# A change to a kernel

A Trainium2 kernel in raw Bass. Each change is traced through the code before it is run; then its result is given, and at the end why.

## The inputs

From the reference program:

~~~python
kernel_name = 'mk_sandwich_d2_jaxref_r4_b7c72c'
~~~

The reference program's inputs, by name, type and shape:

~~~text
L0_attn_x: float32 [8, 512, 512]
L0_ffn_factors: float32 [8, 512, 512]
L0_ffn_bias: float32 [512]
L1_attn_norm_scale: float32 [512]
L1_attn_split_scale: float32 [512]
L1_attn_Wq: float32 [512, 512]
L1_attn_Wk: float32 [128, 512]
L1_attn_Wv: float32 [128, 512]
L1_attn_Wo: float32 [512, 512]
L1_ffn_gate_w: float32 [1408, 512]
L1_ffn_up_w: float32 [1408, 512]
L1_ffn_down_w: float32 [512, 1408]
L1_ffn_gate_s: float32 [1408]
L1_ffn_up_s: float32 [1408]
L1_ffn_down_s: float32 [512]
~~~

## The kernel

This version passes the check below. Parts that the changes do not touch are left out, as marked.

~~~python
from contextlib import ExitStack
import concourse.bass as bass
from concourse import mybir
P = 128
B = 8
N = 512
T = N // P
HEADS = 8
GROUPS = 2
DH = 64
HPG = HEADS // GROUPS
INTER = 1408
# ... lines 13 to 26 left out
def rows_of(dram, b):
    if isinstance(b, int):
        return dram[b, :, :].rearrange("(t p) n -> p t n", p=P)
    return dram[bass.ds(b, 1), :, :].rearrange("a (t p) n -> p (a t) n", p=P)
def blocks_of(row):
    return row.rearrange("p (t c) -> p t c", t=T)
def products(nc, out, pairs):
    for n, (lhsT, rhs) in enumerate(pairs):
        last = nc.tensor.matmul(out, lhsT, rhs, start=(n == 0), stop=(n == len(pairs) - 1))
# ... lines 36 to 88 left out
def attention_and_map(nc, s, resident, x_in, xt_in, factors, bias, x_out, attention_buffers, following):
    if True:
# ... lines 91 to 138 left out
        x_loaded, xt_loaded = sem("x_loaded"), [sem("xt_loaded0"), sem("xt_loaded1")]
# ... lines 140 to 167 left out
        s.mixed_stored, s.first_map = stored, Shared()
# ... lines 169 to 176 left out
        def _(sp):
            def load_x(b):
                sp.dma_start(s.x[:, b * T:(b + 1) * T, :], rows_of(x_in, b)).then_inc(x_loaded, 16)
            def load_half(b, h):
                if b > 0:
                    sp.wait_ge(xtl_ready, (b - 1) * T + 2 * h + 2)
                sp.dma_start(xt[:, 2 * h:2 * h + 2, :],
                             rows_of(xt_in, b)[:, 2 * h:2 * h + 2, :]).then_inc(xt_loaded[h], 16)
            for t in range(T):
                sp.dma_start(s.x[:, t, :], rows_of(x_in, 0)[:, t, :]).then_inc(first_x_loaded[t], 16)
            for b in range(B):
                if b < B - 1:
                    if b > 0:
                        sp.wait_ge(x_loaded, b * 16)
                    else:
                        sp.wait_ge(first_x_loaded[T - 1], 16)
                    load_x(b + 1)
                for h in range(2):
                    load_half(b, h)
                if b == 0:
                    sp.dma_start(s.factor_sum[:, :, :], rows_of(factors, 0)).then_inc(factor_loaded, 16)
# ... lines 198 to 200 left out
            for b in range(B - 1):
                sp.wait_ge(m_added, (b + 1) * T)
                sp.dma_start(rows_of(x_out, b), s.x[:, b * T:(b + 1) * T, :]).then_inc(stored[b], 16)
# ... lines 204 to 206 left out
            def store_last():
                sp.wait_ge(m_added, B * T)
                sp.dma_start(rows_of(x_out, B - 1), s.x[:, (B - 1) * T:, :]).then_inc(stored[B - 1], 16)
            rest.store_last = store_last
        @block.gpsimd
        def _(pool):
            def scales_of(b):
                pool.wait_ge(stats, b + 1)
                nc.gpsimd.tensor_scalar(raw_eps[:, b % T, :], mv[:, :, 1], EPS, EPS, ALU.add, ALU.mult)
                row_scales(nc, s, pool, mv, ve[:, :], rs[:, :], shift[:, :], s.minus_half[:, :],
                           pool_step, b * 2).then_inc(scales, 1)
# ... lines 218 to 242 left out
            def add_factor(b):
# ... lines 244 to 247 left out
                nc.gpsimd.dma_start(s.factor_sum[:, :, :], rows_of(factors, b),
# ... lines 249 to 263 left out
            scales_of(0)
            scaled_x(0, range(T))
            def body(b, p, first, last):
# ... lines 267 to 273 left out
                if first:
                    scales_of(b + 1)
# ... lines 276 to 278 left out
                elif not first:
                    scales_of(b + 1)
# ... lines 281 to 467 left out
        def _(dve):
            def tile_stats(b, t):
                if b == 0:
                    dve.wait_ge(first_x_loaded[t], 16)
                elif t == 0:
                    dve.wait_ge(x_loaded, b * 16)
# ... lines 474 to 476 left out
            def stats_of(b):
                if b > 0:
                    dve.wait_ge(scaled_ready, b * T)
                    dve.wait_ge(scales, b)
                dve.wait_ge(own_bn, b + 1)
                for t in range(T):
                    last = nc.vector.bn_aggr(mv[:, t, :], bn[:, t, :])
                last.then_inc(stats, 1)
# ... lines 485 to 563 left out
            stats_of(0)
            for t in range(T):
                lo_of_xn(0, 0, t)
            def body(b, p, first, last):
# ... lines 568 to 577 left out
                if first:
                    tile_stats(b + 1, 3)
                    stats_of(b + 1)
# ... lines 581 to 587 left out
                elif not first:
                    tile_stats(b + 1, 3)
                    stats_of(b + 1)
# ... lines 591 to 752 left out
                turn(b, p, 0, first)
                scores(b, p, 3, first)
                turn(b, p, 1, first)
                if not first:
                    contexts(b - 1, 1 - p, 2)
                if last:
                    turn(b, p, 2, first)
                    turn(b, p, 3, first)
                if not first:
                    contexts(b - 1, 1 - p, 3)
            def map_turn(b, p, t):
                pe.wait_ge(m_xn_ready, b * T + t + 1)
                if b == 0 and t < 2:
                    pe.wait_ge(exp_ready, B * T - 1 + t)
                else:
                    pe.wait_ge(m_lo_ready, b * T + t - 1)
                for k in range(T):
                    last = nc.tensor.transpose(m_turned[t % 2][:, block_at(k)], m_xn[p][:, t, block_at(k)],
                                               s.identity[:, :])
                last.then_inc(m_turn_ready, 1)
            def mixes(b, p, t):
                if t == 0:
                    if b == 0:
                        pe.wait_ge(weights, 2)
                    pe.wait_ge(m_lo_ready, (b + 1) * T)
                if b == 0 and t >= 2:
                    pe.wait_ge(ctx_normed, (B - 1) * T + t - 1)
                if b > 0:
                    pe.wait_ge(mixed_ready, (b - 1) * T + t + 1)
                products(nc, mix[t][:, :],
                         [(l[p][:, k, block_at(t)], r[:, k, :])
                          for k in range(T) for l, r in ((m_xth, mh), (m_xtl, mh), (m_xth, ml))]).then_inc(mix_ready, 1)
            written_out(body)
            map_turn(0, 0, 0)
            map_turn(0, 0, 1)
            contexts(B - 1, (B - 1) % 2, 0)
            map_turn(0, 0, 2)
            contexts(B - 1, (B - 1) % 2, 1)
            map_turn(0, 0, 3)
            contexts(B - 1, (B - 1) % 2, 2)
            contexts(B - 1, (B - 1) % 2, 3)
            for b in range(1, B):
                for t in range(T):
                    map_turn(b, b % 2, t)
                    mixes(b - 1, 1 - b % 2, t)
            rest.mixes = mixes
def prepare(nc, s):
    s.identity = s.stack.enter_context(nc.sbuf_tensor("identity", [P, P], F32))
    s.minus_half = s.stack.enter_context(nc.sbuf_tensor("minus_half", [P, T], F32))
    s.minus_one = s.stack.enter_context(nc.sbuf_tensor("minus_one", [P, T], F32))
    s.eps_rms = s.stack.enter_context(nc.sbuf_tensor("eps_rms", [P, T], F32))
    s.waits_passed = s.stack.enter_context(nc.semaphore("waits_passed"))
    zeroed = s.stack.enter_context(nc.semaphore("identity_zeroed"))
    with nc.Block() as block:
        @block.gpsimd
        def _(pool):
            nc.gpsimd.memset(s.minus_half[:, :], -0.5)
            nc.gpsimd.memset(s.minus_one[:, :], -1.0)
            nc.gpsimd.memset(s.eps_rms[:, :], EPS_RMS)
            nc.gpsimd.memset(s.identity[:, :], 0.0).then_inc(zeroed, 1)
            pool.wait_ge(zeroed, 1)
            nc.gpsimd.affine_select(out=s.identity[:, :], in_=s.identity[:, :], compare_op=ALU.not_equal,
                                    fill=1.0, base=0, pattern=[[-1, P]], channel_multiplier=1)
HALF = (slice(0, DH), slice(DH, P))
UNITS = HEADS * T
TURN_LAG = 4
OUT_LAG = 9
SUM_LAG = OUT_LAG + 2
# ... lines 821 to 828 stand in the diff
LAST_MAP = (0, 1, 2, 3)
OUTPUT_WEIGHTS = (14, 16, 18, 20)
def side_schedule():
    shares, end = [], {}
    waiting = [(name, 1 if name[0] == "h" or name == "v" else 3 * T) for name in NAMES]
    at = room = 0
    for u in range(UNITS):
        shares.append([])
        room = min(room, 0) + (SHARE_BESIDE_OUT if (u - OUT_LAG) % T < 2 else SHARE if u < 6 * T else SHARE_AT_END)
        while waiting and room >= 0.5:
            name, count = waiting[0]
            cost = 2 if name[0] == "h" or name == "v" else 1
            i = NAMES.index(name)
            earliest = [end[n] + (2 if n[0] == "w" else 3) for n in NAMES[max(i - 2, 0):max(i - 1, 0)] if n in end]
            earliest += {"wo0": [CONVERT[-1] - UNITS + 2], "k": [end.get("h3", 0) + 3],
                         "h0": [H[0] + 2], "h1": [H[1] + 2], "h2": [H[2] + 2], "h3": [H[3] + 2]}.get(name, [])
            if at == 0 and earliest and max(earliest) > u:
                break
            step = min(count - at, max(1, int(room / cost + 0.5)))
            shares[u].append((name, at, at + step, at + step == count))
            room -= step * cost
            at += step
            if at == count:
                end[name] = u
                waiting.pop(0)
                at = 0
    assert not waiting
    return shares, end
SHARES, END = side_schedule()
AHEAD = len(SPLIT) - len(OWN)
WO = [END[f"wo{t}"] for t in range(T)]
RESIDUAL = [at - 1 for at in WO]
NORM = [WO[1] + 4, WO[1] + 5, WO[3] + 4, WO[3] + 5]
ADD = [at + 1 for at in NORM]
LAG = {"vt": 1}
assert max(END[name] + LAG.get(name, 2) for name in SPLIT) < UNITS
def side_at(b, name):
    return side_use(b, name) % 2
def side_use(b, name):
    if isinstance(b, int) and b <= 0:
        return AHEAD + b * len(SPLIT) + SPLIT.index(name)
    j = NAMES.index(name)
    if isinstance(b, int) and b >= B - 1 and name[0] == "w":
        missing = [n for n in NAMES[:j] if n in SPLIT and (b == B or n not in OWN)]
        j -= len(missing) + (AHEAD if b == B else 0)
    return b * len(NAMES) + (AHEAD - T + j)
def side_split(b, name):
    return b * len(SPLIT) + (AHEAD + SPLIT.index(name) + 1)
def side_works(u, first, last, drain):
    return [w for w in SHARES[u] if side_runs(w[0], first, last, drain)]
def side_done(u, first, last, drain, lag):
    return [name for name in NAMES if END[name] + min(lag, LAG.get(name, lag)) == u
            and side_runs(name, first, last, drain)]
def side_runs(name, first, last, drain):
    if name[0] == "w":
        return not first
    return not drain and (not last or name in OWN)
def attention_fetch(nc, s, stack, norm_scale, split_scale, wq_t, wk_t, wv_t, wo_t, x_in):
    def sb(name, shape):
        return stack.enter_context(nc.sbuf_tensor("g_" + name, shape, F32, side="right"))
    s.prob = sb("prob", [P, T, N])
    s.total = sb("total", [P, T, N])
    s.out_sum = sb("out_sum", [P, T, N])
    s.feature = sb("feature", [P, 4, T])
    s.raw_k, s.raw_v = blocks_of(s.out_sum[:, 0, :]), blocks_of(s.out_sum[:, 1, :])
    s.w_loaded = s.stack.enter_context(nc.semaphore("a1_w_loaded"))
    s.x_first_loaded = s.stack.enter_context(nc.semaphore("a1_x_first_loaded"))
    def fetch(sp, when):
# ... lines 897 to 902 left out
        else:
            sp.dma_start(s.x_pair[:, 0, :, :], rows_of(x_in, 0)).then_inc(s.x_first_loaded, 16)
# ... lines 905 to 911 left out
    g.wkh, g.wkl = sb("wkh", [P, T, KV], F32R), sb("wkl", [P, T, KV], F32R)
    g.wvh, g.wvl = sb("wvh", [P, T, KV], F32R), sb("wvl", [P, T, KV], F32R)
    g.hth, g.htl = sb("hth", [P, T, N], F32R), sb("htl", [P, T, N], F32R)
    g.res = sb("res", [P, T, N])
    g.oh, g.ol = sb("oh", [P, T, N], F32R), sb("ol", [P, T, N], F32R)
    g.h, g.xn = sb("h", [P, 2, N]), sb("xn", [P, 2, N])
    g.kh, g.kl = sb("kh", [P, 2, GROUPS, N], F32R), sb("kl", [P, 2, GROUPS, N], F32R)
    g.v = sb("v", [P, 2, T, GROUPS, 2 * DH], F32R)
    g.q = sb("q", [P, HEADS, N], F32R)
    g.pth, g.ptl = sb("pth", [P, 2, T, N], F32R), sb("ptl", [P, 2, T, N], F32R)
    g.woh, g.wol = sb("woh", [P, T, N], F32R), sb("wol", [P, T, N], F32R)
    g.v_lo_part = sb("v_lo_part", [DH, 2, N])
    g.v_turned = sb("v_turned", [P, N])
    g.var, g.power, g.exponents = sb("var", [P, 2, T]), sb("power", [P, 2, T]), sb("exponents", [P, 2, T])
    g.shift = sb("shift", [P, T])
    g.kept = sb("kept", [P, 2, 2, T])
    g.rms, g.inv_rms = sb("rms", [P, T]), sb("inv_rms", [P, T])
    g.hs, g.hshift = sb("hs", [P, T]), sb("hshift", [P, T])
    g.obn, g.omv = sb("obn", [P, T, 6]), sb("omv", [P, T, 2])
    g.ove, g.ors, g.oshift = sb("ove", [P, T]), sb("ors", [P, T]), sb("oshift", [P, T])
    g.neg_max, g.row_sum, g.inv_sum = sb("neg_max", [P, 4]), sb("row_sum", [P, 4]), sb("inv_sum", [P, 4])
    def sem(name):
        return s.stack.enter_context(nc.semaphore("a1_" + name))
    g.features_ready, g.wq_hi, g.wq_lo = sem("features_ready"), sem("wq_hi"), sem("wq_lo")
    g.wkv_hi, g.wkv_lo = sem("wkv_hi"), sem("wkv_lo")
    g.wo_hi, g.wo_lo = sem("wo_hi"), sem("wo_lo")
    return g
def grouped_attention(nc, s, x_in, x_out, fetch, norm_in, following):
    if True:
        def sem(name):
            return s.stack.enter_context(nc.semaphore("a1_" + name))
        own, rest = s.g, s.first_map
        wqh, wql, wkh, wkl, wvh, wvl = own.wqh, own.wql, own.wkh, own.wkl, own.wvh, own.wvl
        woh, wol, hth, htl, res, h, q = own.woh, own.wol, own.hth, own.htl, own.res, own.h, own.q
        kh, kl, v, pth, ptl, oh, ol = own.kh, own.kl, own.v, own.pth, own.ptl, own.oh, own.ol
        v_lo_part, xn, v_turned = own.v_lo_part, own.xn, own.v_turned
        x, prob, total, out_sum, feature = s.x_pair, s.prob, s.total, s.out_sum, s.feature
        bn, mv = norm_in.bn, norm_in.mv
        var, power, exponents = own.var, own.power, own.exponents
        shift, kept, rms, inv_rms, hs, hshift = own.shift, own.kept, own.rms, own.inv_rms, own.hs, own.hshift
        obn, omv, ove, ors, oshift = own.obn, own.omv, own.ove, own.ors, own.oshift
        neg_max, row_sum, inv_sum = own.neg_max, own.row_sum, own.inv_sum
        score, turned, output, side = s.score, s.turned, s.output, s.side
        x_loaded = [s.x_first_loaded, sem("x_loaded1")]
        res_loaded, stored = sem("res_loaded"), sem("stored")
        s.attended_stored = stored
        own_bn, stats, pool_step, scales = norm_in.own_bn, norm_in.stats, sem("pool_step"), sem("scales")
        h_ready, kept_ready, exponents_set = sem("h_ready"), sem("kept_ready"), sem("exponents_set")
        side_ready, side_hi, side_free = sem("side_ready"), sem("side_hi"), sem("side_free")
        scored, max_ready, exp_ready = sem("scored"), sem("max_ready"), sem("exp_ready")
        inv_ready, prob_ready = sem("inv_ready"), sem("prob_ready")
        turn_ready, hi_ready, lo_ready = sem("turn_ready"), sem("hi_ready"), sem("lo_ready")
        out_ready, part_ready, sum_ready = sem("out_ready"), sem("part_ready"), sem("sum_ready")
        oh_ready, ol_ready, k_repeated = sem("oh_ready"), sem("ol_ready"), sem("k_repeated")
        xn_ready, total_ready = sem("xn_ready"), sem("total_ready")
        ostats, opool, oscales = sem("ostats"), sem("opool"), sem("oscales")
        normed_ready, added = sem("normed_ready"), sem("added")
        last_added = sem("last_added")
        block = s.block
        def is_first(b):
            return isinstance(b, int) and b == 0
        @block.sync
        def _(sp):
            def store(b):
                if isinstance(b, int) and b == B - 1:
                    sp.wait_ge(last_added, T)
                else:
# ... lines 979 to 990 stand in the diff
                if not first:
                    sp.wait_ge(stored, b * 16)
                    if b == 1:
                        sp.wait_ge(s.mixed_stored[5], 16)
                    sp.dma_start(res[:, :, :], rows_of(x_in, b - 1)).then_inc(res_loaded, 16)
                    if last:
                        sp.wait_ge(h_ready, B * T)
                        fetch(sp)
                if not last:
                    repeat_k(b, p)
                if not first:
                    store(b - 1)
            def repeat_k(b, p):
                sp.wait_ge(side_free, side_use(b, "k") + 1)
                for part in (kh, kl):
                    for g in range(GROUPS):
                        sp.dma_start(part[HALF[1 - g], 1 - p, g, :].bitcast(F32),
                                     part[HALF[g], 1 - p, g, :].bitcast(F32)).then_inc(k_repeated, 16)
            sp.sem_inc(stored, 16)
            written_out(body)
            sp.wait_ge(stored, B * 16)
            sp.dma_start(res[:, :, :], rows_of(x_in, B - 1)).then_inc(res_loaded, 16)
            store(B - 1)
        @block.gpsimd
        def _(pool):
            pool.sem_inc(added, T)
            pool.sem_inc(ol_ready, T)
            def scales_of(b, p, part):
                at = b * 6
                if part == 0:
                    if not is_first(b):
                        pool.wait_ge(h_ready, b * T)
                        pool.wait_ge(kept_ready, b)
                        if not isinstance(b, int):
                            pool.sem_inc(s.waits_passed, 1)
                    wait_alone(pool, s, stats, b + 1)
                    nc.gpsimd.tensor_scalar(var[:, 0, :], mv[:, :, 1], EPS, None, ALU.add)
                    nc.gpsimd.tensor_copy(var[:, 1, :], mv[:, :, 1])
                    nc.gpsimd.tensor_scalar(shift[:, :], mv[:, :, 0], -1.0, None, ALU.mult).then_inc(pool_step, 1)
                    pool.wait_ge(pool_step, at + 1)
                    nc.gpsimd.tensor_tensor(power[:, :, :], var[:, :, :], exponents[:, :, :],
                                            ALU.pow).then_inc(pool_step, 1)
                    pool.wait_ge(pool_step, at + 2)
                    nc.gpsimd.tensor_tensor(shift[:, :], shift[:, :], power[:, 0, :], ALU.mult)
                elif part == 1:
                    nc.gpsimd.tensor_tensor(rms[:, :], power[:, 1, :], power[:, 0, :], ALU.mult).then_inc(pool_step, 1)
                    pool.wait_ge(pool_step, at + 3)
                    nc.gpsimd.tensor_tensor(rms[:, :], rms[:, :], s.eps_rms[:, :], ALU.add).then_inc(pool_step, 1)
                    pool.wait_ge(pool_step, at + 4)
                    nc.gpsimd.tensor_tensor(inv_rms[:, :], rms[:, :], s.minus_one[:, :],
                                            ALU.pow).then_inc(pool_step, 1)
                    pool.wait_ge(pool_step, at + 5)
                    nc.gpsimd.tensor_tensor(hs[:, :], power[:, 0, :], inv_rms[:, :], ALU.mult).then_inc(pool_step, 1)
                    nc.gpsimd.tensor_tensor(hshift[:, :], shift[:, :], inv_rms[:, :],
                                            ALU.mult).then_inc(scales, 1)
            def keep_scales(b, p):
                if not isinstance(b, int) or b > 1:
                    pool.wait_ge(xn_ready, (b - 1) * T)
                wait_alone(pool, s, scales, b + 1)
                nc.gpsimd.tensor_copy(kept[:, p, 0, :], power[:, 0, :])
                nc.gpsimd.tensor_copy(kept[:, p, 1, :], shift[:, :]).then_inc(kept_ready, 1)
            def normalise(g, u):
                wait_alone(pool, s, inv_ready, g + 1)
                at = u % 4
                nc.gpsimd.tensor_scalar(prob[:, at, :], prob[:, at, :], inv_sum[:, at:at + 1],
                                        1.0, ALU.mult, ALU.mult).then_inc(prob_ready, 1)
            def lo_of_output(b, m):
                pool.wait_ge(oh_ready, b * T + m + 1)
                if b == 0 and m == 0:
                    pool.wait_ge(s.mixed_stored[B - 1], 16)
                nc.gpsimd.tensor_tensor(ol[:, m, :], out_sum[:, m, :], oh[:, m, :].bitcast(F32),
                                        ALU.subtract).then_inc(ol_ready, 1)
            def residual(b, p, t):
                if t == 0:
                    pool.wait_ge(res_loaded, b * 16 + 16)
                pool.wait_ge(total_ready, b * T + t + 1)
                wait_alone(pool, s, kept_ready, b + 1)
                nc.gpsimd.tensor_scalar(xn[:, t % 2, :], res[:, t, :], kept[:, p, 0, t:t + 1],
                                        kept[:, p, 1, t:t + 1], ALU.mult, ALU.add).then_inc(xn_ready, 1)
            def output_scales(b, i):
                half = slice(2 * i, 2 * i + 2)
                pool.wait_ge(ostats, 2 * b + i + 1)
                row_scales(nc, s, pool, omv[:, half, :], ove[:, half], ors[:, half], oshift[:, half],
                           s.minus_half[:, half], opool, b * 4 + i * 2).then_inc(oscales, 1)
            def add(b, t):
                pool.wait_ge(normed_ready, b * T + t + 1)
                nc.gpsimd.tensor_tensor(res[:, t, :], res[:, t, :], total[:, t, :],
                                        ALU.add).then_inc(added, 1)
            nc.gpsimd.memset(exponents[:, 0, :], -0.5)
            nc.gpsimd.memset(exponents[:, 1, :], 0.5).then_inc(exponents_set, 1)
            rest.pool_body(B - 2)
            pool.wait_ge(exponents_set, 1)
            for part in range(2):
                scales_of(0, 0, part)
            keep_scales(0, 0)
            rest.pool_body(B - 1)
            rest.pool_end()
            def output_weights_lo(k):
                pool.wait_ge(own.wo_hi, k + 1)
                nc.gpsimd.tensor_tensor(wol[:, k, :], total[:, k, :], woh[:, k, :].bitcast(F32),
                                        ALU.subtract).then_inc(own.wo_lo, 1)
            def step(b, p, u, first, last, drain):
                if u > 0 or not first:
                    if not drain or u == 0:
                        normalise(b * UNITS + u - 1, u + 3)
                if first and u - 1 in LAST_MAP:
                    rest.add(B - 1, LAST_MAP.index(u - 1))
                if first and u - 1 in OUTPUT_WEIGHTS:
                    output_weights_lo(OUTPUT_WEIGHTS.index(u - 1))
                for m, at in enumerate(CONVERT):
                    if at + 1 == u and not drain:
                        lo_of_output(b, m)
                    if at + 1 - UNITS == u and not first:
                        lo_of_output(b - 1, m)
                if u in RESIDUAL and not first:
                    residual(b - 1, 1 - p, RESIDUAL.index(u))
                for i in range(2):
                    if u == WO[2 * i + 1] + 2 and not first:
                        output_scales(b - 1, i)
# ... lines 1110 to 1119 stand in the diff
            written_out(body)
            for u in range(WO[-1] + 3):
                if u == WO[1]:
                    following.row_scales(nc, s, pool)
                step(B, 0, u, False, True, True)
        @block.scalar
        def _(act):
            def h_of(b, p, t):
                if t == 0:
                    act.wait_ge(scales, b + 1)
                nc.scalar.activation(h[:, t % 2, :], x[:, p, t, :], ACT.Identity, bias=hshift[:, t:t + 1],
                                     scale=hs[:, t:t + 1]).then_inc(h_ready, 1)
            def hi_of(b, p, name):
                act.wait_ge(side_ready, side_use(b, name) + 1)
                src = side[side_at(b, name)]
                if name[0] == "h":
                    t = int(name[1])
                    last = nc.scalar.copy(hth[:, :, t * P:(t + 1) * P], blocks_of(src[:, :]))
                elif name[0] == "q":
                    m = int(name[1])
                    for e, half in enumerate(HALF):
                        last = nc.scalar.copy(q[half, 2 * m + e, :], src[half, :])
                elif name == "k":
                    for g in range(GROUPS):
                        last = nc.scalar.copy(kh[HALF[g], 1 - p, g, :], src[HALF[g], :])
                elif name == "vt":
                    last = nc.scalar.copy(v_turned[:, :], src[:, :])
                else:
                    last = nc.scalar.copy(v[:, p, :, :, 0:DH],
                                          src[:, :].rearrange("p (t g d) -> p t g d", t=T, g=GROUPS))
                last.then_inc(side_hi, 1)
            def exp(g, u, first):
                act.wait_ge(max_ready, g + 1)
                if not (first and u < 4):
                    act.wait_ge(turn_ready, g - 3)
                at = u % 4
                nc.scalar.activation(prob[:, at, :], score[u % 2][:, :], ACT.Exp, bias=neg_max[:, at:at + 1],
                                     scale=1.0, accum_out=row_sum[:, at:at + 1]).then_inc(exp_ready, 1)
            def v_lo_of(head, hd):
                act.wait_ge(out_ready, head + 1)
                nc.scalar.copy(v_lo_part[:, hd % 2, :], output[hd % 2][HALF[1], :]).then_inc(part_ready, 1)
            def output_weights_hi(k):
                if k == 0:
                    act.wait_ge(rest.mix_ready, B * T)
                nc.scalar.copy(woh[:, k, :], total[:, k, :]).then_inc(own.wo_hi, 1)
            def norm(b, t):
                if t % 2 == 0:
                    act.wait_ge(oscales, 2 * b + t // 2 + 1)
                nc.scalar.activation(total[:, t, :], total[:, t, :], ACT.Identity,
                                     bias=oshift[:, t:t + 1], scale=ors[:, t:t + 1]).then_inc(normed_ready, 1)
            act.wait_ge(x_loaded[0], 16)
            act.wait_ge(rest.weights, 2)
            h_of(0, 0, 0)
            h_of(0, 0, 1)
            act.wait_ge(s.mixed_stored[3], 16)
            for t in range(2):
                hi_of(-1, 1, f"h{t}")
                h_of(0, 0, t + 2)
            rest.norm(B - 2, 0)
            hi_of(-1, 1, "h2")
            rest.norm(B - 2, 1)
            hi_of(-1, 1, "h3")
            rest.norm(B - 2, 2)
            rest.norm(B - 2, 3)
            act.wait_ge(rest.turn_ready, B * T)
            hi_of(-1, 1, "k")
            act.wait_ge(rest.mix_ready, (B - 1) * T)
            hi_of(-1, 1, "q0")
            hi_of(-1, 1, "vt")
            def step(b, p, u, first, last, drain):
                g = b * UNITS + u
                turn_u = u - TURN_LAG
                if not (first and turn_u < 0) and not (drain and turn_u >= 0):
# ... lines 1193 to 1198 left out
                for name in side_done(u, first, last, drain, 1):
                    if name in SPLIT:
                        hi_of(b, p, name)
                if not drain:
                    exp(g, u, first)
                if first and u in LAST_MAP:
                    rest.norm(B - 1, LAST_MAP.index(u))
                if first and u in OUTPUT_WEIGHTS:
                    output_weights_hi(OUTPUT_WEIGHTS.index(u))
                done = u - OUT_LAG - 1
                if done % T == 0 and not (first and done < 0) and not (drain and done >= 0):
                    v_lo_of(b * HEADS + done // T, done // T)
                if u in NORM and not first:
                    norm(b - 1, NORM.index(u))
                if u in H and not last and not drain:
                    h_of(b + 1, 1 - p, H.index(u))
# ... lines 1215 to 1221 left out
        def _(dve):
            def stats_of(b, p, t):
                if t == 0:
                    dve.wait_ge(x_loaded[p], (b - p) * 8 + 16)
                    if not is_first(b):
                        dve.wait_ge(stats, b)
                last = nc.vector.bn_stats(bn[:, t, :], x[:, p, t, :])
                if t == T - 1:
                    last.then_inc(own_bn, 1)
                    if not is_first(b):
                        dve.wait_ge(scales, b)
                    wait_alone(dve, s, own_bn, b + 1)
                    for t in range(T):
                        last = nc.vector.bn_aggr(mv[:, t, :], bn[:, t, :])
                    last.then_inc(stats, 1)
            def lo_of(b, p, name):
# ... lines 1238 to 1247 left out
                elif name[0] == "q":
                    m = int(name[1])
                    for e, half in enumerate(HALF):
# ... lines 1251 to 1265 left out
                nc.vector.tensor_tensor(total[:, t, :], side[use % 2][:, :], xn[:, t % 2, :],
                                        ALU.add).then_inc(total_ready, 1)
                dve.wait_ge(total_ready, b * T + t + 1 + 2)
                nc.vector.bn_stats(obn[:, t, :], total[:, t, :]).then_inc(side_free, 1)
                if t % 2 == 1:
                    dve.wait_ge(side_free, use + 1)
                    for t in (t - 1, t):
                        last = nc.vector.bn_aggr(omv[:, t, :], obn[:, t, :])
                    last.then_inc(ostats, 1)
            def sum_of(b, hd):
                dve.wait_ge(part_ready, b * HEADS + hd + 1)
                m = hd // 2
                if hd % 2 == 0 and not (is_first(b) and hd >= 0):
                    dve.wait_ge(ol_ready, b * T + m + 1)
                nc.vector.tensor_tensor(out_sum[HALF[hd % 2], m % T, :], output[hd % 2][HALF[0], :],
                                        v_lo_part[:, hd % 2, :], ALU.add).then_inc(sum_ready, 1)
            def hi_of_output(b, m):
                dve.wait_ge(sum_ready, b * HEADS + 2 * m + 2)
                if b == 0 and m == 0:
                    dve.wait_ge(s.mixed_stored[6], 16)
                nc.vector.tensor_copy(oh[:, m, :], out_sum[:, m, :]).then_inc(oh_ready, 1)
            def mixed_of(t):
                rest.mixed_of(B - 1, t)
                rest.tile_output_stats(B - 1, t)
            dve.sem_inc(total_ready, 2)
            dve.wait_ge(s.mixed_stored[4], 16)
            lo_of(-1, 1, "h0")
            lo_of(-1, 1, "h1")
            mixed_of(0)
            lo_of(-1, 1, "h2")
            lo_of(-1, 1, "h3")
            mixed_of(1)
            mixed_of(2)
            lo_of(-1, 1, "k")
            lo_of(-1, 1, "q0")
            lo_of(-1, 1, "vt")
            mixed_of(3)
            rest.output_stats(B - 1)
            def step(b, p, u, first, last, drain):
                g = b * UNITS + u
                if not drain:
                    dve.wait_ge(scored, g + 1)
                    at = u % 4
                    nc.vector.reduce_max(neg_max[:, at:at + 1], score[u % 2][:, :], AX,
                                         negate=True).then_inc(max_ready, 1)
                if (u > 0 or not first) and (not drain or u == 0):
                    at = (u - 1) % 4
                    dve.wait_ge(exp_ready, g)
                    nc.vector.reciprocal(inv_sum[:, at:at + 1], row_sum[:, at:at + 1]).then_inc(inv_ready, 1)
                for name in side_done(u, first, last, drain, 2):
                    if name in SPLIT:
                        lo_of(b, p, name)
                turn_u = u - TURN_LAG
                if not (first and turn_u < 0) and not (drain and turn_u >= 0):
                    dve.wait_ge(hi_ready, g - TURN_LAG + 1)
                    cols = slice(turn_u % T * P, (turn_u % T + 1) * P)
                    at = (turn_u // T) % 2
                    nc.vector.tensor_tensor(ptl[:, at, :, cols], blocks_of(turned[turn_u % 2][:, :]),
                                            pth[:, at, :, cols].bitcast(F32), ALU.subtract).then_inc(lo_ready, 1)
                for name in side_done(u, first, last, drain, 1):
                    if name not in SPLIT:
                        total_of(b - 1, side_use(b, name), int(name[2]))
                done = u - SUM_LAG
                if done % T == 0 and not (first and done < 0) and not (drain and done >= 0):
                    hd = done // T
                    sum_of(b, hd)
                for m, at in enumerate(CONVERT):
                    if at == u and not drain:
# ... lines 1334 to 1342 stand in the diff
            written_out(body)
            for u in range(WO[-1] + 2):
                if u == WO[0]:
                    dve.wait_ge(s.ffn_x_loaded, 16)
                    following.statistics(nc, dve, [x[:, 0, t, :] for t in range(T)])
                step(B, 0, u, False, True, True)
            for t in range(T):
                dve.wait_ge(normed_ready, (B - 1) * T + t + 1)
                nc.vector.tensor_tensor(res[:, t, :], res[:, t, :], total[:, t, :], ALU.add).then_inc(last_added, 1)
        @block.tensor
        def _(pe):
            def side_bank(use):
                if not (isinstance(use, int) and use < 2):
                    pe.wait_ge(side_free, use - 1)
            def turn_h(b, use, t):
                side_bank(use)
                pe.wait_ge(h_ready, b * T + t + 1)
                for k in range(T):
                    cols = slice(k * P, (k + 1) * P)
                    last = nc.tensor.transpose(side[use % 2][:, cols], h[:, t % 2, cols], s.identity[:, :])
                last.then_inc(side_ready, 1)
            def turn_v(b, use):
                side_bank(use)
                pe.wait_ge(side_hi, side_split(b - 1, "vt"))
                for t in range(T):
                    cols = slice(t * P, (t + 1) * P)
                    last = nc.tensor.transpose(side[use % 2][:, cols], v_turned[:, cols], s.identity[:, :])
                last.then_inc(side_ready, 1)
            def split(lh, ll, rh, rl):
                return ((lh, rh), (ll, rh), (lh, rl))
            def side_share(b, name, start, end, done):
                use, out = side_use(b, name), side[side_at(b, name)]
                if name[0] == "h":
                    return turn_h(b + 1, use, int(name[1]))
                if name == "v":
                    return turn_v(b, use)
                if start == 0:
                    side_bank(use)
                if name == "k" and start == 0:
                    pe.wait_ge(side_free, side_use(b, "h3") + 1)
                if name == "wo0" and start == 0:
                    pe.wait_ge(ol_ready, (b + 1) * T)
                    if b == 1:
                        pe.wait_ge(own.wo_lo, T)
                for m in range(start, end):
                    k, n = m // 3, m % 3
                    if name in ("k", "vt"):
                        wh, wl = (wkh, wkl) if name == "k" else (wvh, wvl)
                        pairs = split(wh[:, k, :], wl[:, k, :], hth[:, k, :], htl[:, k, :])
                    else:
                        cols = slice(int(name[-1]) * P, (int(name[-1]) + 1) * P)
                        pairs = (split(wqh[:, k, cols], wql[:, k, cols], hth[:, k, :], htl[:, k, :])
                                 if name[0] == "q" else
                                 split(oh[:, k, cols], ol[:, k, cols], woh[:, k, :], wol[:, k, :]))
                    last = nc.tensor.matmul(out[:, :], *pairs[n], start=(k == 0 and n == 0),
                                            stop=(k == T - 1 and n == 2))
                if done:
                    last.then_inc(side_ready, 1)
            def last_mix(t):
                rest.mixes(B - 1, (B - 1) % 2, t)
            pe.wait_ge(rest.ctx_normed, B * T)
            turn_h(0, 0, 0)
            turn_h(0, 1, 1)
            last_mix(0)
            turn_h(0, 2, 2)
            turn_h(0, 3, 3)
            last_mix(1)
# ... lines 1410 to 1417 left out
            def step(b, p, u, first, last, drain):
                g = b * UNITS + u
                turn_u = u - TURN_LAG
                if not (first and turn_u < 0) and not (drain and turn_u >= 0):
# ... lines 1422 to 1431 left out
                if not drain:
# ... lines 1433 to 1444 left out
                if out_u % T < 2 and not (first and out_u < 0) and not (drain and out_u >= 0):
# ... lines 1446 to 1458 left out
                for name, start, end, done in side_works(u, first, last, drain):
# ... lines 1460 to 1471 left out
def ffn_fetch(nc, s, gate_t, up_t, down_t, x_in):
    s.ffn_x_loaded = s.stack.enter_context(nc.semaphore("f1_x_first_loaded"))
    s.ffn_raw_loaded = s.stack.enter_context(nc.semaphore("f1_raw_first_loaded"))
    def fetch(sp):
        sp.dma_start(s.x_pair[:, 0, :, :], rows_of(x_in, 0)).then_inc(s.ffn_x_loaded, 16)
        for j, src in enumerate((gate_t, up_t, down_t)):
            sp.dma_start(s.x_pair[:, 1, j, :], src[0, :, :]).then_inc(s.ffn_raw_loaded, 16)
    return fetch
def gated_ffn(nc, s, gate_t, up_t, down_t, gate_s, up_s, down_s, x_in, out, norm_in):
    with ExitStack() as ctx:
# ... lines 1482 to 1507 left out
        x_loaded, stored = [s.ffn_x_loaded, sem("x_loaded1")], sem("stored")
# ... lines 1509 to 1522 left out
        def _(sp):
# ... lines 1524 to 1527 left out
            for i in range(1, IT):
                if i >= 2:
                    sp.wait_ge(wl_ready, i - 1)
                for j, src in enumerate((gate_t, up_t, down_t)):
                    sp.dma_start(raw[i % 2][:, j, :], src[i, :, :]).then_inc(raw_loaded[i % 2], 16)
            sp.wait_ge(wl_ready, IT)
            sp.dma_start(x[:, 1, :, :], rows_of(x_in, 1)).then_inc(x_loaded[1], 16)
            sp.wait_ge(lo_step, 2)
            sp.dma_start(lo_row[:, :], lo_column[:, :]).then_inc(lo_turned, 16)
            def store(b, p):
                sp.wait_ge(added, (b + 2) * T)
                sp.dma_start(rows_of(out, b), x[:, p, :, :]).then_inc(stored, 16)
            def body(b, p, first, last):
                if not first:
                    store(b - 1, 1 - p)
                if not last and not first:
                    sp.wait_ge(stored, b * 16)
                    sp.dma_start(x[:, 1 - p, :, :], rows_of(x_in, b + 1)).then_inc(x_loaded[1 - p], 16)
# ... lines 1546 to 1551 left out
        def _(pool):
            def scales_of(b):
                if not is_first(b):
                    pool.wait_ge(xn_ready, b * T)
                wait_alone(pool, s, stats, b + 1)
                row_scales(nc, s, pool, mv, ve[:, :], rs[:, :], shift[:, :], s.minus_half[:, :],
                           pool_step, b * 2).then_inc(scales, 1)
# ... lines 1559 to 1570 left out
            def body(b, p, first, last):
                for i in range(IT):
# ... lines 1573 to 1577 left out
                    if i == 9 and not first and not last:
                        scales_of(b + 1)
                    lo_of_hidden(b, i, (i + p) % 2)
                if first:
                    scales_of(b + 1)
# ... lines 1583 to 1631 left out
        def _(dve):
            def stats_of(b, p):
                dve.wait_ge(x_loaded[p], (b - p) * 8 + 16)
                if not is_first(b):
                    dve.wait_ge(stats, b)
                for t in range(T):
                    last = nc.vector.bn_stats(bn[:, t, :], x[:, p, t, :])
                last.then_inc(own_bn, 1)
                if not is_first(b):
                    dve.wait_ge(scales, b)
                wait_alone(dve, s, own_bn, b + 1)
                for t in range(T):
                    last = nc.vector.bn_aggr(mv[:, t, :], bn[:, t, :])
                last.then_inc(stats, 1)
# ... lines 1646 to 1679 left out
            def body(b, p, first, last):
                for i in range(IT):
# ... lines 1682 to 1699 left out
                    if i == (IT - 1 if first else 8) and not last:
                        stats_of(b + 1, 1 - p)
# ... lines 1702 to 1719 left out
        def _(pe):
# ... lines 1721 to 1743 left out
            def down_of(b, p, i, first, with_lo):
# ... lines 1745 to 1748 left out
                for t in range(T):
                    cols = slice(t * P, (t + 1) * P)
                    halves = ((hh, wh), (hl, wh), (hh, wl)) if with_lo else ((hh, wh), (hl, wh))
                    for n, (l, r) in enumerate(halves):
# ... lines 1753 to 1779 left out
def four_blocks(nc, x_in, xt_in, factors, bias, norm_scale, split_scale, wq_t, wk_t, wv_t, wo_t,
# ... lines 1781 to 1783 left out
    with ExitStack() as stack:
# ... lines 1785 to 1789 left out
        with ExitStack() as tensors, ExitStack() as started, ExitStack() as banks, nc.Block() as s.block:
# ... lines 1791 to 1796 left out
            attention_and_map(nc, s, ExitStack(), x_in, xt_in, factors, bias, x_mixed, attention_buffers,
# ... lines 1798 to 1826 left out
~~~

## The check

Each version is built for the chip and then run in the instruction-level simulator with its race detector on. The run must end, and the outputs must be finite and agree with the reference within bounds. A version can fail by a data race, a semaphore race, a deadlock, NaN or inf, wrong values, a read of memory that it has not written, or a refusal by the build. The simulator fills memory that was never written with NaN and refuses most reads of bytes that still belong to an earlier tile. The race detector takes semaphore waits and drains, with what follows from them, as order. Queue order serves between TensorE's matmuls and transposes, except in the row-tile case below; on another engine it does not order a compute instruction's write after an earlier compute instruction's read, whatever the distance. It also counts as data races, when nothing orders them, two engines on one PSUM bank and 32-partition quadrant, reads included; two matmuls from different row tiles of one tiling mode into one bank and quadrant; and two Pool instructions in which different Q7 cores both read or both write the same 16 partitions, the cores being counted from each operand's start partition. A wait on an engine's compute instruction covers its earlier compute instructions. Most reads of SBUF or PSUM bytes last written under another tensor's name are refused, padding included.

## Change 1, to the kernel above

~~~diff
--- before.py
+++ after.py
@@ -821,8 +821,9 @@
 NAMES = ["v", "q1", "q2", "q3", "h0", "h1", "wo0", "wo1", "h2", "h3", "wo2", "k", "wo3", "q0", "vt"]
 SPLIT = [name for name in NAMES if name[0] != "w"]
 OWN = ("v", "q1", "q2", "q3")
-STATS = (0, 1, 2, 2)
-SCALES = (3, 4)
+FIRST_STATS, FIRST_SCALES = (0, 1, 2, 2), (3, 4)
+STATS = (16, 18, 21, 22)
+SCALES = (23, 24)
 H = (5, 6, 8, 11)
 CONVERT = (25, 26, 32, 39)
 SHARE, SHARE_AT_END, SHARE_BESIDE_OUT = 8, 7, 3
@@ -979,12 +980,15 @@
                     sp.wait_ge(added, (b + 2) * T)
                 sp.dma_start(rows_of(x_out, b), res[:, :, :]).then_inc(stored, 16)
             def body(b, p, first, last):
-                if not last:
-                    if not first:
-                        sp.wait_ge(h_ready, b * T)
-                        sp.wait_ge(x_loaded[1 - p], (b + 1 - (1 - p)) * 8)
-                    sp.wait_ge(s.mixed_stored[b + 1], 16)
-                    sp.dma_start(x[:, 1 - p, :, :], rows_of(x_in, b + 1)).then_inc(x_loaded[1 - p], 16)
+                def load_x(b, p):
+                    sp.wait_ge(s.mixed_stored[b], 16)
+                    sp.dma_start(x[:, p, :, :], rows_of(x_in, b)).then_inc(x_loaded[p], 16)
+                if first:
+                    load_x(1, 1)
+                if b < B - 2:
+                    sp.wait_ge(h_ready, (b + 1) * T)
+                    sp.wait_ge(x_loaded[p], (b - p) * 8 + 16)
+                    load_x(b + 2, p)
                 if first:
                     repeat_k(-1, 1)
                     rest.store_last()
@@ -1110,10 +1114,12 @@
                 if u in ADD and not first and not drain:
                     add(b - 1, ADD.index(u))
                 if not last and not drain:
-                    if u in SCALES:
-                        scales_of(b + 1, 1 - p, SCALES.index(u))
+                    if first and u in FIRST_SCALES:
+                        scales_of(1, 1, FIRST_SCALES.index(u))
                     if u == WO[-1] + 1:
                         keep_scales(b + 1, 1 - p)
+                    if u in SCALES and b < B - 2:
+                        scales_of(b + 2, p, SCALES.index(u))
             def body(b, p, first, last):
                 for u in range(UNITS):
                     step(b, p, u, first, last, False)
@@ -1334,9 +1340,11 @@
                         hi_of_output(b, m)
                     if at - UNITS == u and not first:
                         hi_of_output(b - 1, m)
-                for t, at in enumerate(STATS):
-                    if at == u and not last and not drain:
-                        stats_of(b + 1, 1 - p, t)
+                for t in range(T):
+                    if first and u == FIRST_STATS[t]:
+                        stats_of(1, 1, t)
+                    if u == STATS[t] and b < B - 2:
+                        stats_of(b + 2, p, t)
             def body(b, p, first, last):
                 for u in range(UNITS):
                     step(b, p, u, first, last, False)
~~~

### Trace

1. Diff in order.
 - Constants: the old `STATS`/`SCALES` values become `FIRST_STATS`, `FIRST_SCALES`. The new ones are `STATS = (16, 18, 21, 22)` and `SCALES = (23, 24)`.
 - Sync `body`: x for batch b+2 is now loaded into `x[:, p]` during batch b, and batch 1 is loaded first. It touches `x_loaded`, `h_ready` and `mixed_stored`.
 - Pool `step`: `scales_of(1, 1, ·)` at u = 3, 4 of the first batch, and `scales_of(b + 2, p, ·)` at u = 23, 24. `keep_scales(b + 1, 1 - p)` stays at `u == WO[-1] + 1`. It touches `var`, `power`, `shift`, `hs`, `hshift`, `kept`, `scales`, `kept_ready`.
 - Vector `step`: `stats_of(1, 1, t)` early in the first batch, then `stats_of(b + 2, p, t)` at the new units. It touches `bn`, `mv`, `own_bn`, `stats`.

2. Sync loads, batch 0. `load_x(1, 1)` raises `x_loaded[1]` to 16. Next come `h_ready >= 4`, `x_loaded[0] >= 16`, and `load_x(2, 0)`, giving `x_loaded[0]` = 32. Could that load overwrite x of batch 0 before its readers finish? The four `h_of(0, 0, t)` are counted by `h_ready`. They follow `act.wait_ge(scales, b + 1)`, and scales follow stats on the same x. Both readers are therefore covered.
 Batch 1 waits `h_ready >= 8`, `x_loaded[1] >= (1-1)*8+16 = 16`, then loads batch 3. The last trip that loads is b = 5, fetching batch 7 into slot 1 with `x_loaded[1] >= 48`: batches 1, 3 and 5 have arrived, so the count agrees.

3. Could the earlier wait on `h_ready >= 4` hold back `repeat_k(-1, 1)` or `rest.store_last()` in a circle? The first four h tiles need the first `scales`, `rest.weights`, `mixed_stored[3]` and the first side transposes. `h_of(0, 0, 3)` follows `hi_of(-1, 1, "h1")`, which needs only `turn_h(0, 1, 1)`. In the printed lines none of these needs `k_repeated` or the last store. No circle appears there.

4. Vector statistics. `stats_of(1, 1, ·)` runs at u = 0, 1, 2, 2 with `x_loaded[1] >= 16` and `stats >= 1`, as before. For batch 0, `stats_of(2, 0, 0)` at u = 16 waits `x_loaded[0] >= (2-0)*8+16 = 32`, which step 2 supplies, and `stats >= 2`. At u = 22 it waits `scales >= 2`, met by `scales_of(1, 1, 1)` at Pool's u = 4, and then `own_bn >= 3`. `mv` is rewritten only after that `scales` wait, so the older readers of `mv` are done. This engine can raise `stats` to 3 in batch 0.

5. Pool, first trip at u = 3, 4. `scales_of(1, 1, 0)` waits `h_ready >= 4` and `kept_ready >= 1`. `keep_scales(0, 0)` ran before the loop and increments `kept_ready` to 1. The wait is met.

6. Pool at u = 23 of batch 0 calls `scales_of(2, 0, 0)`. It begins with `pool.wait_ge(h_ready, b * T)`, so 8, then `pool.wait_ge(kept_ready, b)`, so 2. `h_ready` reaches 8 from `h_of(1, 1, ·)` at H = 5, 6, 8, 11. The second increment of `kept_ready` is the one in `keep_scales(1, 1)`, at `u == WO[-1] + 1` of the same batch. Is that unit before or after 23? `WO[-1]` is `END["wo3"]`, so the schedule must be run.

7. Run `side_schedule()` with shares 8 (7 from u = 24), and 3 where (u-9)%4 < 2, which is u ≡ 1, 2 mod 4.
 - u=0: v ends, q1 takes 6. u=1, 2: q1 takes 3 and 3, and ends at 2.
 - u=3: q2 takes 8 (earliest 0+3). u=4: its last 4; q3 needs u >= 5.
 - u=5, 6: q3 takes 3 and 3. u=7: it takes 6 and ends; h0 (earliest 7) ends at 7.
 - u=8, 9: h1 needs 10. u=10: h1 ends, wo0 takes 1. u=11: 8. u=12: 3, wo0 ends; wo1 needs 13.
 - u=13, 14: wo1 takes 3 and 3. u=15: 6, wo1 ends; h2 ends.
 - u=16: h3 needs 17. u=17: h3 ends; wo2 needs 18. u=18: 3. u=19: 8. u=20: 1, wo2 ends; k takes 7.
 - u=21: k takes 3. u=22: 2, k ends; wo3 (earliest 22) takes 1. u=23: 8. u=24: 3, wo3 ends.
 So `WO` = [12, 15, 20, 24]. Continuing, q0 ends at 27 and vt at 30. With its lag of 1, vt reaches 31 < 32, which agrees with the assert on `UNITS`.

8. `keep_scales(1, 1)` is therefore issued at u = 25, two steps after `scales_of(2, 0, 0)` at u = 23, on the same Pool stream. The wait is a sequencer wait in Pool's own instruction stream, and the Trainium skill (architecture overview) gives each engine one stream with one program counter. Pool cannot reach u = 25 without passing u = 23.

9. Can another increment satisfy it? The only printed one on `kept_ready` is in `keep_scales`. The two `pool.sem_inc` calls at the start raise `added` and `ol_ready`. The old placement asked for b+1 at u = 3 of batch b, exactly the number of keeps already made, so no extra credit is implied. At u = 23 of batch 0 the value is 1 against a needed 2.

10. What stops with Pool? The `normalise` calls after that point give no more `prob_ready`, and `scales` never reaches 3. Dependent work on the other engines runs out, and sync's later stores wait on `added`. Nothing outside Pool can release it.

11. Weighing: the x loads and statistics are ordered by the waits in steps 2 and 4. The Pool order is fixed by the code and independent of timing: a wait for `kept_ready >= 2` stands before the instruction that makes it 2. No earlier race shows in the changed lines. The forecast is that the run stops in batch 0 at Pool's u = 23.

Verdict before the run: it deadlocks (chance of passing: 3 in 100).

### Result

The version deadlocked.

~~~text
DeadlockException: Deadlock detected!
simulate(): machine quiescent with 18 timeline(s) still parked — deadlock:
  core 0 I-3922: parked on SemWait { wait: SyncWait { sync_type: semaphore, id: 192, ant_name: Some("a1_side_free"), wait_mode: sem_ge_imm, wait_value: Some(30), wait_reg: None }, receive_overhead_ns: 0 }
  core 0 I-4170: parked on SemWait { wait: SyncWait { sync_type: semaphore, id: 188, ant_name: Some("a1_kept_ready"), wait_mode: sem_ge_imm, wait_value: Some(2), wait_reg: None }, receive_overhead_ns: 8 }
  core 0 I-5329: parked on SemWait { wait: SyncWait { sync_type: semaphore, id: 198, ant_name: Some("a1_turn_ready"), wait_mode: sem_ge_imm, wait_value: Some(24), wait_reg: None }, receive_overhead_ns: 8 }
  core 0 I-7172: parked on SemWait { wait: SyncWait { sync_type: semaphore, id: 193, ant_name: Some("a1_scored"), wait_mode: sem_ge_imm, wait_value: Some(28), wait_reg: None }, receive_overhead_ns: 7 }
[cut]
~~~

## Trying a fix

Step 8 found it: `a1_kept_ready` at wait value 2 is Pool's wait in `scales_of(2, 0, 0)` at u = 23, ahead of `keep_scales(1, 1)` at u = 25. `SCALES` must follow `WO[-1] + 1`; moving it leaves `keep_scales` behind the last `residual`, at u = 23.

~~~diff
--- before.py
+++ after.py
@@ -824,5 +824,5 @@
 FIRST_STATS, FIRST_SCALES = (0, 1, 2, 2), (3, 4)
 STATS = (16, 18, 21, 22)
-SCALES = (23, 24)
+SCALES = (26, 27)
 H = (5, 6, 8, 11)
 CONVERT = (25, 26, 32, 39)
~~~

At u = 25 `keep_scales(b + 1, 1 - p)` raises `kept_ready` to b + 2, which `scales_of(b + 2, p, 0)` asks for at u = 26. Its `scales` increment at u = 27 still precedes `h_of` at u = 5 and `stats_of` at u = 22 of the next batch. The remaining risk is a fault behind the deadlock, in the early x loads or left-out lines; the printed waits order those loads, so a pass is likely. Chance of passing: 88 in 100.

The patched version passed the check.

The pass confirms that the two moved units close the deadlock and that the check finds no fault behind it; the patched version was not run on a chip. The patch cures the order and keeps the early loads and statistics, giving up only three units of lead for the scales. "`SCALES` must follow `WO[-1] + 1`" is too strict: within a step `keep_scales` stands before `scales_of`, so u = 25 meets the wait too.

## Why change 1 failed

One engine's stream runs under one program counter, as the Trainium skill's architecture overview has it, so a wait cannot be met by an increment that stands behind it in the same stream. Before the change, `scales_of(b + 1, ...)` at u = 3 needed b + 1 keeps, all issued earlier: the first ahead of the loop, the others in earlier batches. A chip would hang too, though no chip run is given.

The trace in hindsight. Steps 6 to 8 decided it: the needed value at u = 23, the schedule run giving `WO` = [12, 15, 20, 24], and the keep at u = 25. A recount of the schedule agrees, q0 ending at 27 and vt at 30 included. The message settles step 9's question about extra credit, since `a1_kept_ready` never reached 2. It also indicates that sync passed the early loads of step 3: the wait for `side_free` 30 fits `repeat_k` of batch 1. The patched version keeps the new loads and statistics of steps 2 and 4, and they passed the simulator there. Step 3 leaned on printed lines only, with TensorE lines left out.

To carry over. When a change moves a block with a semaphore wait to an earlier point of an engine's loop, compute the unit at which the increment it needs is issued; if that increment stands later on the same engine, and no other increments bring the semaphore to the awaited value, the wait cannot be met.
